# The `Count` helper that keeps running semaphore targets in engine registers: naming of the object it follows

A Trainium2 kernel in raw Bass, reviewed for correctness before it was run.

## The reference

~~~python
import numpy as np
import jax
import jax.numpy as jnp
def _softmax(x, axis=-1):
    return jax.nn.softmax(x, axis=axis)
def _gelu(x):
    return jax.nn.gelu(x, approximate=True)
def _silu(x):
    return jax.nn.silu(x)
def _sigmoid(x):
    return jax.nn.sigmoid(x)
def _layernorm(x, axis=-1, eps=1e-05):
    m = jnp.mean(x, axis=axis, keepdims=True)
    v = jnp.var(x, axis=axis, keepdims=True)
    return (x - m) / jnp.sqrt(v + eps)
def _scatter_add(tgt, idx, src, axis=0):
    return tgt.at[idx].add(src)
def _segment_sum(src, seg, n):
    return jax.ops.segment_sum(src, seg, n)
kernel_name = 'mk_gnn_resnorm_d4_gnn_r64_7ea0d1'
def setup_inputs(seed: int=0):
    np.random.seed(seed)
    _w = jnp.asarray
    def _rec_inputs():
        import jax
        import jax.numpy as jnp
        _gk = jax.random.key(seed)
        x = -0.000202 + 1 * jax.random.normal(jax.random.fold_in(_gk, 1), (100000, 128), jnp.float32)
        src = jax.random.randint(jax.random.fold_in(_gk, 2), (25000,), 0, 100000, jnp.int32)
        dst = jax.random.randint(jax.random.fold_in(_gk, 3), (25000,), 0, 100000, jnp.int32)
        _o = jnp.argsort(dst, stable=True)
        src = src[_o]
        dst = dst[_o]
        edge_attr3_10x16 = -6.74381e-05 + 0.999835 * jax.random.normal(jax.random.fold_in(_gk, 12), (25000, 10, 16), jnp.float32)
        edge_weight = jax.random.uniform(jax.random.fold_in(_gk, 14), (25000,), jnp.float32, 0.0, 1)
        return (x, src, dst, edge_attr3_10x16, edge_weight)
    x, src, dst, edge_attr3_10x16, edge_weight = _rec_inputs()
    def _L0_gnn_setup():
        import jax, jax.numpy as jnp
        import numpy as np
        LOG2 = 0.6931471805599453
        N_NODES = 50000
        N_EDGES = 500000
        NUM_HEADS = 10
        NUM_FILTERS = 16
        HIDDEN = 128
        key = jax.random.key(seed)
        ks = jax.random.split(key, 6)
        v = jax.random.normal(ks[0], (N_NODES, HIDDEN), dtype=jnp.float32)
        e = jax.random.normal(ks[1], (N_EDGES, NUM_HEADS, NUM_FILTERS), dtype=jnp.float32)
        edge_index = jax.random.randint(ks[2], (2, N_EDGES), 0, N_NODES, dtype=jnp.int64)
        d_in = NUM_HEADS * NUM_FILTERS
        W1 = jax.random.normal(ks[3], (HIDDEN, d_in), dtype=jnp.float32) * (1.0 / np.sqrt(d_in))
        b1 = jnp.zeros((HIDDEN,), dtype=jnp.float32)
        W2 = jax.random.normal(ks[4], (HIDDEN, HIDDEN), dtype=jnp.float32) * (1.0 / np.sqrt(HIDDEN))
        b2 = jnp.zeros((HIDDEN,), dtype=jnp.float32)
        return {'v': v, 'e': e, 'edge_index': edge_index, 'W1': W1, 'b1': b1, 'W2': W2, 'b2': b2}
    _L0_gnn_all = _L0_gnn_setup()
    _L0_gnn_in = {k: v for k, v in _L0_gnn_all.items() if k in ('W1', 'b1', 'W2', 'b2')}
    del _L0_gnn_all
    def _L1_gnn_setup():
        import jax, jax.numpy as jnp
        import numpy as np
        N_NODES = 50000
        N_EDGES = 12500
        D_IN = 128
        D_OUT = 128
        key = jax.random.key(seed)
        k = jax.random.split(key, 6)
        feat = jax.random.normal(k[0], (N_NODES, D_IN), dtype=jnp.float32)
        edge_weight = jax.random.uniform(k[1], (N_EDGES,), dtype=jnp.float32)
        src_idx = jax.random.randint(k[2], (N_EDGES,), 0, N_NODES, dtype=jnp.int32)
        dst_idx = jax.random.randint(k[3], (N_EDGES,), 0, N_NODES, dtype=jnp.int32)
        gain = float(np.sqrt(2.0))
        bound = gain * float(np.sqrt(6.0 / (D_IN + D_OUT)))
        W_self = jax.random.uniform(k[4], (D_OUT, D_IN), dtype=jnp.float32, minval=-bound, maxval=bound)
        W_neigh = jax.random.uniform(k[5], (D_OUT, D_IN), dtype=jnp.float32, minval=-bound, maxval=bound)
        b_self = jnp.zeros((D_OUT,), dtype=jnp.float32)
        b_neigh = jnp.zeros((D_OUT,), dtype=jnp.float32)
        return {'feat': feat, 'edge_weight': edge_weight, 'src_idx': src_idx, 'dst_idx': dst_idx, 'W_self': W_self, 'b_self': b_self, 'W_neigh': W_neigh, 'b_neigh': b_neigh}
    _L1_gnn_all = _L1_gnn_setup()
    _L1_gnn_in = {k: v for k, v in _L1_gnn_all.items() if k in ('W_self', 'b_self', 'W_neigh', 'b_neigh')}
    del _L1_gnn_all
    def _L2_gnn_setup():
        import jax, jax.numpy as jnp
        import numpy as np
        N_NODES = 100000
        N_EDGES = 25000
        F_IN = 128
        F_OUT = 128
        key = jax.random.key(seed)
        k1, k2, k3, k4, k5 = jax.random.split(key, 5)
        features = jax.random.normal(k1, (N_NODES, F_IN), dtype=jnp.float32)
        scale = float(np.sqrt(2.0 / (F_IN + F_OUT)))
        w_s = jax.random.normal(k2, (F_IN, F_OUT), dtype=jnp.float32) * scale
        w_n = jax.random.normal(k3, (F_IN, F_OUT), dtype=jnp.float32) * scale
        src = jax.random.randint(k4, (N_EDGES,), 0, N_NODES, dtype=jnp.int32)
        dst = jax.random.randint(k5, (N_EDGES,), 0, N_NODES, dtype=jnp.int32)
        return {'features': features, 'w_s': w_s, 'w_n': w_n, 'src': src, 'dst': dst}
    _L2_gnn_all = _L2_gnn_setup()
    _L2_gnn_in = {k: v for k, v in _L2_gnn_all.items() if k in ('w_s', 'w_n')}
    del _L2_gnn_all
    def _L3_gnn_setup():
        import jax, jax.numpy as jnp
        import numpy as np
        N_NODES = 30000
        IN_CH = 128
        HID_CH = 256
        K = 3
        N_EDGES = 7500
        def _norm_weights(edge_index, n):
            src, dst = (edge_index[0], edge_index[1])
            mask = src != dst
            ones = jnp.where(mask, 1.0, 0.0)
            deg = jax.ops.segment_sum(ones, src, num_segments=n)
            dis = jnp.where(deg > 0, deg ** (-0.5), 0.0)
            w = jnp.where(mask, -dis[src] * dis[dst], 0.0)
            return (src, dst, w)
        def _cheb_conv(x, src, dst, w, W, b, n):
            def lap(h):
                return jax.ops.segment_sum(w[:, None] * h[src], dst, num_segments=n)
            Tx_prev = x
            out = x @ W[0]
            if W.shape[0] > 1:
                Tx_cur = lap(x)
                out = out + Tx_cur @ W[1]
                for k in range(2, W.shape[0]):
                    Tx_next = 2.0 * lap(Tx_cur) - Tx_prev
                    out = out + Tx_next @ W[k]
                    Tx_prev, Tx_cur = (Tx_cur, Tx_next)
            return out + b
        key = jax.random.key(seed)
        k1, k2, k3, k4, k5, k6 = jax.random.split(key, 6)
        x = jax.random.normal(k1, (N_NODES, IN_CH), dtype=jnp.float32)
        edge_index = jax.random.randint(k2, (2, N_EDGES), 0, N_NODES, dtype=jnp.int64)
        s1 = (1.0 / (IN_CH * K)) ** 0.5
        s2 = (1.0 / (HID_CH * K)) ** 0.5
        W1 = jax.random.uniform(k3, (K, IN_CH, HID_CH), jnp.float32, -s1, s1)
        b1 = jax.random.uniform(k4, (HID_CH,), jnp.float32, -s1, s1)
        W2 = jax.random.uniform(k5, (K, HID_CH, IN_CH), jnp.float32, -s2, s2)
        b2 = jax.random.uniform(k6, (IN_CH,), jnp.float32, -s2, s2)
        return {'x': x, 'edge_index': edge_index, 'W1': W1, 'b1': b1, 'W2': W2, 'b2': b2}
    _L3_gnn_all = _L3_gnn_setup()
    _L3_gnn_in = {k: v for k, v in _L3_gnn_all.items() if k in ('W1', 'b1', 'W2', 'b2')}
    del _L3_gnn_all
    return {'x': x, 'src': src, 'dst': dst, 'edge_attr3_10x16': edge_attr3_10x16, 'edge_weight': edge_weight, 'L0_gnn_W1': _L0_gnn_in['W1'], 'L0_gnn_b1': _L0_gnn_in['b1'], 'L0_gnn_W2': _L0_gnn_in['W2'], 'L0_gnn_b2': _L0_gnn_in['b2'], 'L1_gnn_W_self': _L1_gnn_in['W_self'], 'L1_gnn_b_self': _L1_gnn_in['b_self'], 'L1_gnn_W_neigh': _L1_gnn_in['W_neigh'], 'L1_gnn_b_neigh': _L1_gnn_in['b_neigh'], 'L2_gnn_w_s': _L2_gnn_in['w_s'], 'L2_gnn_w_n': _L2_gnn_in['w_n'], 'L3_gnn_W1': _L3_gnn_in['W1'], 'L3_gnn_b1': _L3_gnn_in['b1'], 'L3_gnn_W2': _L3_gnn_in['W2'], 'L3_gnn_b2': _L3_gnn_in['b2']}
def reference(x, src, dst, edge_attr3_10x16, edge_weight, L0_gnn_W1, L0_gnn_b1, L0_gnn_W2, L0_gnn_b2, L1_gnn_W_self, L1_gnn_b_self, L1_gnn_W_neigh, L1_gnn_b_neigh, L2_gnn_w_s, L2_gnn_w_n, L3_gnn_W1, L3_gnn_b1, L3_gnn_W2, L3_gnn_b2):
    import jax
    import jax.numpy as jnp
    def _L0_gnn_ref(v, e, edge_index, W1, b1, W2, b2):
        import jax, jax.numpy as jnp
        import numpy as np
        LOG2 = 0.6931471805599453
        N_NODES = 50000
        N_EDGES = 500000
        NUM_HEADS = 10
        NUM_FILTERS = 16
        HIDDEN = 128
        i = edge_index[1]
        E = e.shape[0]
        e_flat = e.reshape(E, -1)
        agg = jax.ops.segment_sum(e_flat, i, num_segments=v.shape[0])
        h = agg @ W1.T + b1
        h = jax.nn.softplus(h) - LOG2
        h = h @ W2.T + b2
        return v + h
    def _L1_gnn_ref(feat, edge_weight, src_idx, dst_idx, W_self, b_self, W_neigh, b_neigh):
        import jax, jax.numpy as jnp
        import numpy as np
        N_NODES = 50000
        N_EDGES = 12500
        D_IN = 128
        D_OUT = 128
        msgs = feat[src_idx] * edge_weight[:, None]
        neigh = jax.ops.segment_sum(msgs, dst_idx, num_segments=feat.shape[0])
        ws = jax.ops.segment_sum(edge_weight, dst_idx, num_segments=feat.shape[0])
        h_neigh = neigh / jnp.maximum(ws, 1.0)[:, None]
        rst = (feat @ W_self.T + b_self + h_neigh @ W_neigh.T + b_neigh) / 2.0
        return rst
    def _L2_gnn_ref(features, w_s, w_n, src, dst):
        import jax, jax.numpy as jnp
        import numpy as np
        N_NODES = 100000
        N_EDGES = 25000
        F_IN = 128
        F_OUT = 128
        self_conv = features @ w_s
        nbr_conv = features @ w_n
        messages = nbr_conv[src]
        n = features.shape[0]
        agg = jax.ops.segment_sum(messages, dst, num_segments=n)
        return jax.nn.relu(self_conv + agg)
    def _L3_gnn_ref(x, edge_index, W1, b1, W2, b2):
        import jax, jax.numpy as jnp
        import numpy as np
        N_NODES = 30000
        IN_CH = 128
        HID_CH = 256
        K = 3
        N_EDGES = 7500
        def _norm_weights(edge_index, n):
            src, dst = (edge_index[0], edge_index[1])
            mask = src != dst
            ones = jnp.where(mask, 1.0, 0.0)
            deg = jax.ops.segment_sum(ones, src, num_segments=n)
            dis = jnp.where(deg > 0, deg ** (-0.5), 0.0)
            w = jnp.where(mask, -dis[src] * dis[dst], 0.0)
            return (src, dst, w)
        def _cheb_conv(x, src, dst, w, W, b, n):
            def lap(h):
                return jax.ops.segment_sum(w[:, None] * h[src], dst, num_segments=n)
            Tx_prev = x
            out = x @ W[0]
            if W.shape[0] > 1:
                Tx_cur = lap(x)
                out = out + Tx_cur @ W[1]
                for k in range(2, W.shape[0]):
                    Tx_next = 2.0 * lap(Tx_cur) - Tx_prev
                    out = out + Tx_next @ W[k]
                    Tx_prev, Tx_cur = (Tx_cur, Tx_next)
            return out + b
        n = x.shape[0]
        src, dst, w = _norm_weights(edge_index, n)
        h = jax.nn.relu(_cheb_conv(x, src, dst, w, W1, b1, n))
        return _cheb_conv(h, src, dst, w, W2, b2, n)
    edge_index = jnp.stack([src, dst])
    x = _layernorm(x + _L0_gnn_ref(x, edge_attr3_10x16, edge_index, L0_gnn_W1, L0_gnn_b1, L0_gnn_W2, L0_gnn_b2), axis=-1)
    x = _layernorm(x + _L1_gnn_ref(x, edge_weight, src, dst, L1_gnn_W_self, L1_gnn_b_self, L1_gnn_W_neigh, L1_gnn_b_neigh), axis=-1)
    x = _layernorm(x + _L2_gnn_ref(x, L2_gnn_w_s, L2_gnn_w_n, src, dst), axis=-1)
    x = _layernorm(x + _L3_gnn_ref(x, edge_index, L3_gnn_W1, L3_gnn_b1, L3_gnn_W2, L3_gnn_b2), axis=-1)
    return x
_drawn_inputs = setup_inputs
def setup_inputs(seed=0):
    import zlib
    import numpy as np
    out = dict(_drawn_inputs(seed))
    spreads = {'L0_gnn_b1': (0.0, 0.1),
     'L0_gnn_b2': (0.0, 0.1),
     'L1_gnn_b_self': (0.0, 0.1),
     'L1_gnn_b_neigh': (0.0, 0.1)}
    factors = {'L3_gnn_b1': 6.248}
    for name, (base, spread) in spreads.items():
        noise = np.random.default_rng([zlib.crc32(name.encode()), seed]).standard_normal(out[name].shape)
        drawn = base * np.exp(spread * noise) if base else spread * noise
        out[name] = jnp.asarray(drawn.astype(out[name].dtype))
    for name, factor in factors.items():
        out[name] = (out[name] * factor).astype(out[name].dtype)
    return out
~~~

## The kernel before

This version passed the check below.

Parts that the change does not touch are left out, as marked.

~~~python
from contextlib import ExitStack
import concourse.bass as bass
from concourse import mybir
F32 = mybir.dt.float32
F16 = mybir.dt.float16
I32 = mybir.dt.int32
ALU = mybir.AluOpType
ACT = mybir.ActivationFunctionType
P = 128
NODES = 100000
EDGES = 25000
ATTR = 160
HID = 256
TILES = -(-EDGES // P)
QUADS = TILES // 4
SLOTS = TILES * P
FULL = EDGES // P
REST = EDGES - FULL * P
BLOCKS = -(-NODES // 512)
LAST_BLOCK = NODES - 512
PAD = 1 << 20
BINS = -(-NODES // P)
EPS = 1e-5
assert TILES == 4 * QUADS and QUADS % 2 == 1 and BLOCKS % 2 == 0
class Turn:
    def __init__(self, reg, c):
        self.reg, self.c, self.b = reg, c, c & 1
    def less(self, k):
        return Turn(self.reg, self.c - k)
    def lin(self, scale, add=0):
        if self.reg is None:
            return scale * self.c + add
        r, k = (self.reg if scale == 1 else self.reg * scale), scale * self.c + add
        return r + k if k else r
    def inside(self, n):
        return self.reg is not None or 0 <= self.c < n
class Signal:
    def __init__(self, sem, per, turns):
        self.sem, self.per, self.start, at = sem, per, {}, 0
        for p, n in per.items():
            self.start[p] = at
            at += turns[p] * n
    def value(self, p, g, back=0, k=None):
        return g.less(back).lin(self.per[p], self.start[p] + (self.per[p] if k is None else k))
    def wait(self, eng, p, g, back=0, k=None):
        if g.reg is not None or g.c >= back:
            eng.wait_ge(self.sem, self.value(p, g, back, k))
class Transfer:
    def __init__(self, sems, n, turns):
        self.sems, self.n, self.start, self.end, at = sems, n, {}, {}, [0, 0]
        for p in n:
            self.start[p] = tuple(at)
            at = [at[b] + 16 * n[p] * ((turns[p] + 1 - b) // 2) for b in range(2)]
            self.end[p] = tuple(at)
    def wait(self, eng, p, g, back=0):
        if g.reg is not None or g.c >= back:
            g, n = g.less(back), self.n[p]
            eng.wait_ge(self.sems[g.b], g.lin(8 * n, self.start[p][g.b] + 16 * n - 8 * n * g.b))
    def wait_all(self, eng, p):
        for b in range(2):
            eng.wait_ge(self.sems[b], self.end[p][b])
class Count:
    def __init__(self, eng, name, signal, behind=0):
        self.eng, self.reg, self.signal, self.behind = eng, eng.alloc_register(name), signal, behind
    def begin(self, p, g):
        self.eng.reg_mov(self.reg, self.signal.value(p, g, self.behind))
    def wait(self, p, g):
        if g.reg is None:
            self.signal.wait(self.eng, p, g)
        else:
            self.eng.wait_ge(self.signal.sem, self.reg)
            self.eng.reg_add(self.reg, self.reg, self.signal.per[p])
def run_turns(eng, p, n, lead, tail, body, counts=(), last=1):
    end = (n - last) // 2 * 2
    for c in range(lead):
        body(Turn(None, c))
    for count in counts:
        count.begin(p, Turn(None, lead))
    with eng.Fori(lead, end - 1, 2) as i:
        body(Turn(i, 0))
        body(Turn(i, 1))
    for c in range(end, n + tail):
        body(Turn(None, c))
def gnn_kernel(nc, x, src, dst, attr, ew, W1, b1, W2, b2, Wself, bself, Wneigh, bneigh, ws, wn, G1, gb1, G2, gb2, out):
    ctx = ExitStack()
    with ctx:
        def sb(name, shape, dt=F32):
            return ctx.enter_context(nc.sbuf_tensor(name, shape, dt))
        def sem(name):
            return ctx.enter_context(nc.semaphore(name))
        def dram(name, shape):
            return nc.dram_tensor(name, shape, F32).ap()
        state1, state2, state3 = (dram(f"state{n}", (2 * SLOTS, P)) for n in (1, 2, 3))
        state_h = dram("state_h", (2 * SLOTS, HID))
        lap1, lap2 = dram("lap1", (SLOTS + P, P)), dram("lap2", (SLOTS + P, P))
        lap1_cols = dram("lap1_cols", (QUADS, P, 512))
        near_out, most_out = dram("near_out", (SLOTS, P)), dram("most_out", (SLOTS, P))
        node_table = dram("node_table", (P * BINS, 2))
        def one(v, g):
            return v[g.c] if g.reg is None else v[bass.ds(g.lin(1), 1)].rearrange("a p k d -> (a p) k d")
        def quad_of(t, g, half=0):
            return one(t[half * SLOTS:(half + 1) * SLOTS, :].rearrange("(q p k) d -> q p k d", p=P, k=4), g)
        def block_of(t, g):
            if g.reg is None and g.c == BLOCKS - 1:
                return t[LAST_BLOCK:NODES, :].rearrange("(p k) d -> p k d", k=4)
            return one(t[0:(BLOCKS - 1) * 512, :].rearrange("(q p k) d -> q p k d", p=P, k=4), g)
        dst_row = sb("dst_row", [P, 1 + SLOTS], I32)
        dst_col, ew_col, lap_w, mask = (sb(n, [P, TILES]) for n in ("dst_col", "ew_col", "lap_w", "mask"))
        src_g, dst_g, rows_of_src, rows_of_lap, out_row = (
            sb(n, [P, TILES], I32) for n in ("src_g", "dst_g", "rows_of_src", "rows_of_lap", "out_row"))
        look_idx = sb("look_idx", [P, TILES, 2], I32)
        looked = sb("looked", [P, TILES, 4])
        zero_i = sb("zero_i", [P, 4], I32)
        ident, center, half_center, ones, A1, wn_c, ws_sb, wn_sb, W1Ta, W2T = (
            sb(n, [P, P]) for n in ("ident", "center", "half_center", "ones", "A1", "wn_c", "ws_sb", "wn_sb", "W1Ta", "W2T"))
        W1Tb = sb("W1Tb", [32, P])
        G02, Gm1, G2x2 = (sb(n, [P, HID]) for n in ("G02", "Gm1", "G2x2"))
        V02 = sb("V02", [P, 2, P])
        V12 = sb("V12", [P, 2, HID])
        c0h, b1c, b2h, gb2_row = (sb(n, [P, P]) for n in ("c0h", "b1c", "b2h", "gb2_row"))
        gb1_row = sb("gb1_row", [P, HID])
        gb1_col = sb("gb1_col", [P, 2])
        b1_col, bs_col, bn_col, sp_col = (sb(n, [P, 1]) for n in ("b1_col", "bs_col", "bn_col", "sp_col"))
        consts = sb("consts", [P, 4])
        EPS4, EPS1, EPS2, HALF = (consts[:, n:n + 1] for n in range(4))
        xin, y0, y1, u2, x3, x3b, outb = (sb(n, [P, 2, 4, P]) for n in ("xin", "y0", "y1", "u2", "x3", "x3b", "outb"))
        yTa, yTb, yTc, y3 = (sb(n, [P, 4, P]) for n in ("yTa", "yTb", "yTc", "y3"))
        hT = sb("hT", [P, 2, 4, P])
        rows, hb = (sb(n, [P, 2, 4, HID]) for n in ("rows", "hb"))
        cont = sb("cont", [P, 2, 4, P], F16)
        zeros = sb("zeros", [P, P])
        unused = sb("unused", [P, 4, P], mybir.dt.bfloat16)
        ssum, tmpv, negm = (sb(n, [P, 2, 4]) for n in ("ssum", "tmpv", "negm"))
        bn = sb("bn", [P, 3, 4, 6])
        mv = sb("mv", [P, 3, 2, 4, 2])
        sd, rs = sb("sd", [P, 4, 2, 4]), sb("rs", [P, 4, 2, 4])
        idx, idx_out = sb("idx", [P, 2, 4], I32), sb("idx_out", [P, 2, 4], I32)
        lk = sb("lk", [P, 2, 4])
        sel, agg_a, agg_b, lap_in = u2, x3, x3b, y0
        ps = ctx.enter_context(nc.psum_tensor("ps", [P, 8, 512], F32))
        def bank(n):
            return ps[:, n, :].rearrange("p (k d) -> p k d", k=4)
        def wide(n):
            return ps[:, n:n + 2, :].rearrange("p n (k d) -> p (n k) d", d=HID)
        def all4(row):
            return row.unsqueeze(1).to_broadcast([P, 4, row.shape[1]])
        turns = {"tgt0": QUADS, "src0": QUADS, "nodes": BLOCKS, "index": 0, "L1": QUADS, "L2": QUADS, "T1": QUADS,
                 "T2": QUADS, "LH": QUADS, "LU": QUADS}
        PASSES = list(turns)
        AGG = ["tgt0", "L1", "L2", "T1", "T2", "LH", "LU"]
        def signal(name, per):
            per = per if isinstance(per, dict) else {p: 1 for p in per.split()}
            return Signal(sem(name), per, turns)
        def transfer(name, **n):
            return Transfer([sem(name + "_even"), sem(name + "_odd")], n, turns)
        x_gathered = transfer("x_gathered", tgt0=4, src0=4)
        attr_in = transfer("attr_in", tgt0=1)
        out_scattered = transfer("out_scattered", LU=4)
        x_in = transfer("x_in", nodes=1, L1=1, L2=1, T2=1, LH=1, LU=1)
        rows_in = transfer("rows_in", L1=4, L2=4, T1=4, T2=4, LH=4, LU=4)
        tail_in = sem("tail_in")
        look_in = transfer("look_in", nodes=2)
        lap_arrived = transfer("lap_arrived", T2=1)
        out_st = transfer("out_st", tgt0=1, src0=1, nodes=1, L1=1, L2=1, T1=1, T2=1, LH=1)
        more_st = transfer("more_st", src0=1, T1=1, T2=1, LH=1)
        x3_st = transfer("x3_st", src0=1)
        h_st = transfer("h_st", src0=1)
        staged = signal("staged", "tgt0 src0 nodes L1 L2 T1 T2 LH LU")
        out_staged = signal("out_staged", "LU")
        y0_made = signal("y0_made", "src0 nodes")
        x3_made = signal("x3_made", "src0 nodes")
        x3b_made = signal("x3b_made", "nodes")
        bn0, mv0, rs0, y1_made = (signal(n, "src0 nodes") for n in ("bn0", "mv0", "rs0", "y1_made"))
        u2_made, bn2, mv2, tv2, rs2 = (signal(n, "src0 nodes") for n in ("u2_made", "bn2", "mv2", "tv2", "rs2"))
        y3_made, bn3, mv3, rs3, looked_up = (signal(n, "nodes") for n in ("y3_made", "bn3", "mv3", "rs3", "looked_up"))
        x1_made, rs1, x2_made, h_biased = (signal(n, "src0") for n in ("x1_made", "rs1", "x2_made", "h_biased"))
        selected = signal("selected", {p: 1 for p in AGG})
        carried = signal("carried", {p: 8 if p in ("tgt0", "L1", "LH") else 4 for p in AGG})
        step = signal("step", {"tgt0": 2, "L1": 4, "L2": 1, "T2": 1, "LU": 1})
        softplus_in, softplus_made = signal("softplus_in", "tgt0"), signal("softplus_made", "tgt0")
        bn_e, mv_e = signal("bn_e", "tgt0 L1 L2 LU"), signal("mv_e", "tgt0 L1 L2 LU")
        rs_e = signal("rs_e", "L1 L2 LU")
        out_made = signal("out_made", "tgt0 nodes L1 L2 T2 LH LU")
        y0T_kept, sd0, y1T_kept, squared, x3T_kept, sd2 = (
            signal(n, "src0 nodes") for n in ("y0T_kept", "sd0", "y1T_kept", "squared", "x3T_kept", "sd2"))
        sd1, h_kept = signal("sd1", "src0"), signal("h_kept", "src0 T2")
        sd3 = signal("sd3", "nodes")
        hidden = signal("hidden", {"nodes": 2, "T2": 2})
        softplus = signal("softplus", {"tgt0": 4})
        sd_e = signal("sd_e", "tgt0 L1 L2 LU")
        turned_kept = signal("turned_kept", "L1 L2 T1 T2")
        u_kept = signal("u_kept", "LH")
        y0_turned, p1_made, y1_turned, p2_made, x3_turned, h_made = (
            signal(n, "src0 nodes") for n in ("y0_turned", "p1_made", "y1_turned", "p2_made", "x3_turned", "h_made"))
        p3_made = signal("p3_made", "nodes")
        summed = signal("summed", {p: 1 for p in AGG})
        turned = signal("turned", "L1 L2 T1 T2 LU")
        first_product = signal("first_product", "tgt0 T2")
        product = signal("product", "tgt0 L1 L2 T2 LH")
        h_turned = signal("h_turned", "T2")
        loaded, pads, zeroed, tables_st, fixed, vstep, tstep, astep, pstep, alink, dlink, roots_in, hots, counted = (
            sem(n) for n in ("loaded", "pads", "zeroed", "tables_st", "fixed", "vstep", "tstep", "astep", "pstep",
                             "alink", "dlink", "roots_in", "hots", "counted"))
        seam = sem("seam")
        def enter(eng, p):
            eng.wait_ge(seam, 5 * (PASSES.index(p) + 1))
        def skip(eng, p):
            enter(eng, p)
            leave(eng)
        def leave(eng):
            eng.drain().then_inc(seam, 1)
        def flat(t):
            return t[:].rearrange("p a k d -> p (a k d)")
        def cols(t, n, dt=F32):
            v = flat(t)[:, n * TILES:(n + 1) * TILES]
            return v if dt == F32 else v.bitcast(dt)
        src_i, dst_i, nxt_i, t_i, s_i = (cols(xin, n, I32) for n in range(5))
        a_src, b_src, a_dst, b_dst, rep = (cols(y0, n) for n in range(5))
        v_tile, v_lane, src_f, nxt_f = (cols(y1, n) for n in range(4))
        s2_i, t_f, has = cols(outb, 0, I32), cols(outb, 1), cols(outb, 2)
        hot = hb[:].rearrange("p a k d -> p (a k d)").bitcast(F16)
        hot_bin = [[hot[:, (2 * b + j) * BINS:(2 * b + j + 1) * BINS] for j in range(2)] for b in range(2)]
        hot_lane = [[hot[:, 4 * BINS + (3 * b + j) * P:4 * BINS + (3 * b + j + 1) * P] for j in range(3)] for b in range(2)]
        iotas = y3[:].rearrange("p k d -> p (k d)").bitcast(F16)
        iota_bin, iota_lane = iotas[:, 0:BINS], iotas[:, BINS:BINS + P]
        table = rows[:].rearrange("p a k d -> p (a k d)")[:, 0:2 * BINS].rearrange("p (n c) -> p n c", c=2)
        raw_G1 = flat(x3)[:, 0:3 * HID].rearrange("p (n d) -> p n d", n=3)
        raw_G2 = flat(x3b)[:, 0:6 * P].rearrange("p (n d) -> p n d", n=6)
        raw = yTa[:].rearrange("p k d -> p (k d)")
        raw_W1, raw_W2, raw_Ws = raw[:, 0:ATTR], raw[:, ATTR:ATTR + P], raw[:, ATTR + P:ATTR + 2 * P]
        raw_Wn, Bm, BtC, bcol = (yTb[:, n, :] for n in range(4))
        spb, = (yTc[:, n, :] for n in range(1))
        LOADS = 24
        V_COLS, V_WEIGHTS, V_BTC, V_TABLE = 1, 2, 3, 4
        block = ctx.enter_context(nc.Block())
        @block.sync
        def _(sp):
            def load(dst_ap, src_ap):
                sp.dma_start(dst_ap, src_ap).then_inc(loaded, 16)
            def row(v):
                return v.rearrange("(a n) -> a n", a=1)
            with nc.allow_non_contiguous_dma("edge lists with an edge per partition; columns of biases"):
                sp.wait_ge(pads, 1)
                for t, s, n in ((src_i, src, EDGES), (dst_i, dst, EDGES), (nxt_i, dst[1:EDGES], EDGES - 1),
                                (ew_col, ew, EDGES)):
                    load(t[:, 0:FULL], s[0:FULL * P].rearrange("(t p) -> p t", p=P))
                    load(t[0:n - FULL * P, FULL:TILES], s[FULL * P:n].rearrange("(p t) -> p t", t=1))
                load(dst_row[:, 1:1 + EDGES], row(dst).to_broadcast([P, EDGES]))
                load(raw_W1, W1)
                load(raw_W2, W2)
                load(raw_Ws, Wself)
                load(raw_Wn, Wneigh)
                load(ws_sb[:, :], ws)
                load(wn_sb[:, :], wn)
                load(raw_G1, G1.rearrange("n p d -> p n d"))
                load(raw_G2, G2.rearrange("n (j p) d -> p (n j) d", p=P))
                for t, s in ((b1_col, b1), (bs_col, bself), (bn_col, bneigh)):
                    load(t[:, :], s.rearrange("(p a) -> p a", a=1))
                load(gb1_col[:, :], gb1.rearrange("(j p) -> p j", p=P))
                load(b2h[:, :], row(b2).to_broadcast([P, P]))
                load(gb2_row[:, :], row(gb2).to_broadcast([P, P]))
                load(gb1_row[:, :], row(gb1).to_broadcast([P, HID]))
            sp.wait_ge(fixed, 1)
            sp.dma_start(lap1[SLOTS:SLOTS + P, :], zeros[:, :]).then_inc(tables_st, 16)
            sp.dma_start(lap2[SLOTS:SLOTS + P, :], zeros[:, :]).then_inc(tables_st, 16)
            sp.wait_ge(vstep, V_TABLE)
            sp.dma_start(node_table.rearrange("(p n) c -> p n c", p=P), table).then_inc(tables_st, 16)
            sp.wait_ge(loaded, 16 * LOADS)
            sp.wait_ge(tables_st, 48)
            leave(sp)
            def edge_pass(p, state=None, half=0, store=None):
                def state_load(g):
# ... lines 273 to 309 left out
            def attr_load(g):
                if not g.inside(QUADS):
                    return
                summed.wait(sp, "tgt0", g, back=2)
                if g.reg is None and g.c == QUADS - 1:
                    v = attr[(QUADS - 1) * 512:FULL * P, :].rearrange("(k p) d -> p k d", p=P)
                    sp.dma_start(rows[:, g.b, 0:3, 0:ATTR], v).then_inc(attr_in.sems[g.b], 16)
# ... lines 317 to 345 left out
            def nodes_turn(g):
                x_load(g.less(-1))
                g4 = g.less(4)
                if g4.inside(BLOCKS):
                    out_made.wait(sp, "nodes", g4)
                    if g4.reg is None and g4.c == BLOCKS - 1:
                        out_st.wait(sp, "nodes", g4, back=1)
                    sp.dma_start(block_of(out, g4), outb[:, g4.b]).then_inc(out_st.sems[g4.b], 16)
# ... lines 354 to 366 left out
        def _(pool):
# ... lines 368 to 385 left out
            staged_count = Count(pool, "staged_count", staged)
            rs2_count = Count(pool, "rs2_count", rs2, behind=2)
            out_count = Count(pool, "out_count", out_made)
            def gather(p, g, table_, index, dest, width, sems, waits):
# ... lines 390 to 399 left out
            def tgt0_turn(g):
                gather("tgt0", g, x, dst_g, xin, P, x_gathered, [(step, 2)])
                if g.reg is None and g.c == QUADS - 1:
                    summed.wait(pool, "tgt0", g, back=2)
                    gp.memset(rows[:, g.b, 3, 0:ATTR], 0.0).then_inc(zeroed, 1)
# ... lines 405 to 435 left out
            gather("src0", Turn(None, 0), x, src_g, xin, P, x_gathered, [])
            staged_count.behind = -1
            run_turns(pool, "src0", QUADS, 6, 4, row_pass("src0", QUADS, src_rows), [staged_count, rs2_count])
            staged_count.behind = 0
            leave(pool)
            def look(g):
# ... lines 442 to 480 left out
            gather("LU", Turn(None, 0), lap2, rows_of_lap, rows, P, rows_in, [])
            staged_count.behind = -1
            run_turns(pool, "LU", QUADS, 2, 0, last_turn, [staged_count, out_count])
            out_scattered.wait_all(pool, "LU")
        @block.vector
        def _(dve):
# ... lines 487 to 524 left out
            def one_hot(g):
                if g.reg is not None or g.c >= 2:
                    dve.wait_ge(counted, g.lin(1, -1))
                c = bass.ds(g.lin(1), 1)
# ... lines 529 to 576 left out
            def edge_pass(p, weight=None):
                bn_count = bn_e_count
                two = carried.per[p] == 8
                def select(g):
                    if not g.inside(QUADS):
# ... lines 582 to 592 left out
                def carry(g):
# ... lines 594 to 604 left out
                    for k in range(4):
                        for t, bk, np_ in parts:
                            if n >= len(parts):
                                carried.wait(dve, p, g, k=n - len(parts) + 1)
                            elif g.reg is not None or g.c > 0:
                                carried.wait(dve, p, g, back=1, k=carried.per[p] - len(parts) + n + 1)
                            before = t[0:np_, g.b, k - 1, P - 1:P] if k else t[0:np_, 1 - g.b, 3, P - 1:P]
                            v.scalar_tensor_tensor(t[0:np_, g.b, k, :], cont[0:np_, g.b, k, :], before,
# ... lines 613 to 684 left out
                select(Turn(None, 0))
                run_turns(dve, p, QUADS, 2, 0, turn, [bn_e_count] if p in bn_e.per else [])
                leave(dve)
            bn_e_count = Count(dve, "bn_e_count", bn_e)
# ... lines 689 to 817 left out
        def _(act):
# ... lines 819 to 837 left out
            def edge_pass(p):
                def turn(g):
# ... lines 840 to 869 left out
                    if p == "LH":
                        product.wait(act, p, g)
                        more_st.wait(act, p, g, back=2)
                        a.activation(y1[:, g.b], bank(7), ACT.Copy).then_inc(u_kept.sem, 1)
                    if p in sd_e.per:
                        root(p, g, sd_e, mv_e, sd[:, 0, g.b, :], mv[:, 0, g.b, :, 1], EPS1)
                enter(act, p)
# ... lines 877 to 925 left out
        def _(pe):
# ... lines 927 to 929 left out
            def count_tile(g):
                first, last = (g.reg is None and g.c == c for c in (0, TILES - 1))
                pe.wait_ge(hots, g.lin(1, 1))
                (bin_s, bin_d), (lane_s, lane_t, lane_l) = hot_bin[g.b], hot_lane[g.b]
# ... lines 934 to 956 left out
            def edge_pass(p):
                def sums(g):
                    if not g.inside(QUADS):
                        return
                    (attr_in if p == "tgt0" else rows_in).wait(pe, p, g)
                    if p == "tgt0" and g.reg is None and g.c == QUADS - 1:
                        pe.wait_ge(zeroed, 1)
                        pe.wait_ge(tail_in, 16)
# ... lines 965 to 1108 left out
_INS = ["x", "src", "dst", "edge_attr3_10x16", "edge_weight", "L0_gnn_W1", "L0_gnn_b1", "L0_gnn_W2", "L0_gnn_b2",
        "L1_gnn_W_self", "L1_gnn_b_self", "L1_gnn_W_neigh", "L1_gnn_b_neigh", "L2_gnn_w_s", "L2_gnn_w_n",
        "L3_gnn_W1", "L3_gnn_b1", "L3_gnn_W2", "L3_gnn_b2"]
def kernel(**inputs):
# ... lines 1113 to 1118 left out
    for name in _INS:
# ... lines 1120 to 1123 left out
        args.append(nc.dram_tensor(f"in_{name}_dram", a.shape, _mybir.dt.from_np(a.dtype), kind="ExternalInput").ap())
    args.append(nc.dram_tensor("out_0_dram", (NODES, P), _mybir.dt.float32, kind="ExternalOutput").ap())
# ... lines 1126 to 1129 left out
~~~

## The change

`Count` holds in an engine register the next value a semaphore must reach, so that turns inside a hardware loop can wait without recomputing a linear expression of the loop variable. The edit gives the followed object a neutral name, `what`, in the constructor and in `begin` and `wait`. The emitted register moves, waits and adds are meant to be the same as before.

~~~diff
--- before.py
+++ after.py
@@ -59,18 +59,18 @@
     def wait_all(self, eng, p):
         for b in range(2):
             eng.wait_ge(self.sems[b], self.end[p][b])
 class Count:
-    def __init__(self, eng, name, signal, behind=0):
-        self.eng, self.reg, self.signal, self.behind = eng, eng.alloc_register(name), signal, behind
+    def __init__(self, eng, name, what, behind=0):
+        self.eng, self.reg, self.what, self.behind = eng, eng.alloc_register(name), what, behind
     def begin(self, p, g):
-        self.eng.reg_mov(self.reg, self.signal.value(p, g, self.behind))
+        self.eng.reg_mov(self.reg, self.what.value(p, g, self.behind))
     def wait(self, p, g):
         if g.reg is None:
-            self.signal.wait(self.eng, p, g)
+            self.what.wait(self.eng, p, g)
         else:
-            self.eng.wait_ge(self.signal.sem, self.reg)
-            self.eng.reg_add(self.reg, self.reg, self.signal.per[p])
+            self.eng.wait_ge(self.what.sem, self.reg)
+            self.eng.reg_add(self.reg, self.reg, self.what.per[p])
 def run_turns(eng, p, n, lead, tail, body, counts=(), last=1):
     end = (n - last) // 2 * 2
     for c in range(lead):
         body(Turn(None, c))
~~~

## The check

The check is the build for the chip, then a run in the instruction-level simulator with its race detector on. The run must end, and the outputs must be finite and agree with the reference within bounds. The ways it can end:

A. it passes
B. a data race: two accesses to the same memory (SBUF, PSUM or DRAM) that nothing orders, a PSUM bank conflict among them
C. a semaphore race: a wait that different increments can meet, or an increment or clear that is not ordered with a wait and can change what the wait sees
D. deadlock or hang: instructions wait on each other for ever, whether the build finds the cycle, the simulator stops, or the run times out
E. NaN or inf turns up in an output or on the way
F. wrong values: finite, but they differ from the reference by more than the check allows
G. a read of memory that was never written or still holds another tile's data, or an access out of bounds
H. the build refuses the kernel: no space, an operand or instruction that the hardware rules do not allow, or a check of the builder such as low-precision accumulation
I. the chip stops the program with an error

## The review, before the run

The diff touches one class. The constructor's third parameter and its attribute go from `signal` to `what`. All four uses inside the class follow: `self.what.value(p, g, self.behind)`, `self.what.wait(self.eng, p, g)`, `self.what.sem` and `self.what.per[p]`. No `self.signal` remains in the class.

**Callers.** The visible constructions pass the object by position: `Count(pool, "staged_count", staged)`, `Count(pool, "rs2_count", rs2, behind=2)`, `Count(pool, "out_count", out_made)` and `Count(dve, "bn_e_count", bn_e)`. The one keyword used, `behind`, keeps its name. All four objects are `Signal` instances, which have `value`, `wait`, `sem` and `per`. A `Transfer` would lack `value`, `sem` and `per`, but none is passed in the code shown.

**Outside access to the attribute.** Visible code outside the class sets only `.behind`, as in `staged_count.behind = -1`, and passes counts to `run_turns`, which calls only `count.begin`. A left-out line that reads `some_count.signal`, or constructs with `signal=`, would raise an error while the kernel is built. That is the only route by which this edit can break anything, and it deserves the least trust. The local `def signal(name, per)` in `gnn_kernel` is a separate name in another scope and is unaffected.

**Counts with numbers.** `TILES` = 196, `QUADS` = 49 and `BLOCKS` = 196, so the assertion holds.
- For `src0`, `run_turns(pool, "src0", QUADS, 6, 4, ...)` gives `end` = 48. The loop `Fori(6, 47, 2)` makes 21 trips over turns 6 to 47, and turns 48 to 52 are unrolled.
- `staged_count` has `behind` = -1 there. `begin` gives `Turn(None, 6).less(-1)`, which is turn 7, and `lin(1, 49 + 1)` = 57. The start of 49 comes from the `tgt0` turns.
- `rs2_count` with `behind=2` starts at 4 + 1 = 5.
- Each wait in the loop still adds `per[p]`, which is 1 for these signals, after `wait_ge`.

These values are the same before and after the edit.

**Unrolled turns.** With `g.reg is None`, `wait` still calls the signal's own `wait` with the turn the caller gives, so the immediate targets are unchanged.

**Registers.** `eng.alloc_register(name)` is called with the same names in the same order. `reg_mov`, `wait_ge` and `reg_add` keep their order and operands.

**Races and semaphores.** No wait, increment, `drain` or seam moves. `enter` still waits for five arrivals per pass and `leave` still gives one per engine. Every ordering of `rows`, `xin`, `outb`, the statistics tiles and the state tables is that of the version that passed.

**PSUM, memory and layout.** No bank, tile, access pattern, dtype or DMA changes. Double buffering by `g.b` and the reuse of tiles under aliases such as `sel` = `u2` and `lap_in` = `y0` are untouched. The `zeroed` and `tail_in` waits that guard the last attribute quad still stand.

**Numerics.** No arithmetic on data changes, so outputs should match those of the version before.

With the class consistent and the visible callers positional, the instruction stream should be the same, and the earlier pass carries over.

Chances: A 97%, B 0.3%, C 0.3%, D 0.4%, E 0.1%, F 0.4%, G 0.2%, H 1.2%, I 0.1%.

Forecast: A

## The result

The version passed the check.

## Why

The diff renames one attribute of one class. The constructor stores `self.what`, and every use inside the class follows: `self.what.value(p, g, self.behind)`, `self.what.wait(self.eng, p, g)`, `self.what.sem` and `self.what.per[p]`. Nothing in the class still reads `self.signal`, so `begin` and `wait` emit the same register move, wait and add as before.

**Callers.** The four constructions shown pass the object by position, for example `Count(pool, "rs2_count", rs2, behind=2)`. The only keyword used is `behind`, and its name is unchanged. Outside the class the visible code only assigns `.behind`, gives one count a second name (`bn_count = bn_e_count`) or hands the count to `run_turns`, which calls `count.begin`. The left-out lines cannot be read, but the diff does not touch them and the build succeeded. No line executed in the build therefore reads the old name or passes it as a keyword. An assignment to `.signal` from outside would have raised nothing; the code shown has none.

**Register targets.** `QUADS` is 49. In `run_turns(pool, "src0", QUADS, 6, 4, ...)`, `end` is 48, so the loop covers turns 6 to 47 in 21 trips and turns 48 to 52 are unrolled. With `behind` at -1, `staged_count` begins at turn 7, where `g.less(back).lin(...)` gives 7 + 49 + 1 = 57. `rs2_count` begins at 4 + 1 = 5. Each wait in the loop then runs `self.eng.reg_add(self.reg, self.reg, self.what.per[p])`, an add of 1. Neither side of these sums changes.

**Ordering elsewhere.** The diff moves no wait, increment, drain, DMA, tile or PSUM bank. The passes still meet at `eng.wait_ge(seam, 5 * (PASSES.index(p) + 1))`. What kept `rows`, `xin`, `outb` and the aliased tiles safe in the earlier version is unchanged. That version passed the same check, and this settles most of the question.

**Small slips that would break it (not run).**
- One missed use, such as `self.signal.sem` in the `else` branch, would raise a Python attribute error while the kernel is built, as soon as a register-based turn is emitted.
- A left-out caller written with `signal=` would be refused at its construction, also during the build.
- The neutral name might invite a `Transfer`. That class has no `value`, `sem` or `per`, so `begin` would fail.
- An add smaller than the true step would leave the target behind. The wait would then be met too early, and the buffers it guards could race.
- An add larger than the true step would ask for a value not yet due, and could hang the engine.

**Not settled.** The result shows that the version passes. It does not compare the two instruction streams; that they are equal is read from the diff. No run isolates `Count`, and the ordering in the left-out lines rests on the two passes rather than on reading.

## On a chip

The diff shows no change to the instructions, so whatever a simulator pass left open for the earlier version is left open here, and no chip run is shown for either. One chip fact to check against is on the VectorE page of the Trainium skill ("VectorE: DVE Perf Modes"), which reports stale reads on silicon between two consecutive VectorE instructions with no semaphore between them; whether every such pair in the left-out lines carries a wait cannot be read here.

## The review in hindsight

The forecast of A was right. The deciding step was to list every use of the attribute inside `Count`, confirm that "No `self.signal` remains in the class", and then check that the visible constructions are positional and that visible outside code sets only `.behind`. That reduced the risk to one named route, a left-out line using the old keyword or attribute, which the review placed under the build. The passing result closes that route for every read and keyword the build executed.

The numbers worked out for `src0`, 57 and 5, are correct. They show what the helper computes, but the rename could not have altered them. One gap is small: the review called a read or a keyword the only route, but a left-out assignment to `.signal`, of the kind made to `.behind`, would raise nothing and leave the count on its old object.

## What to carry to other kernels

For a rename in a helper that emits instructions, search for every use of the old name: inside the class, at keyword arguments of its callers, and at attribute accesses from outside. A missed read or keyword fails in Python when the build runs that line, so it is a different hazard from a change to a count or a wait. A missed assignment from outside raises nothing and leaves the helper on its old object. If all uses follow and no operand or order changes, an earlier pass of the same check is good ground to expect another. It is still worth confirming that the diff holds nothing else, such as a changed step in `reg_add`.
